# A change to a kernel

A Trainium2 kernel in Tile. Each change is traced through the code before it is run; then its result is given, and at the end why.

## The reference

~~~python
import numpy as np
import jax
import jax.numpy as jnp
def _softmax(x, axis=-1):
    return jax.nn.softmax(x, axis=axis)
def _gelu(x):
    return jax.nn.gelu(x, approximate=True)
def _silu(x):
    return jax.nn.silu(x)
def _sigmoid(x):
    return jax.nn.sigmoid(x)
def _layernorm(x, axis=-1, eps=1e-05):
    m = jnp.mean(x, axis=axis, keepdims=True)
    v = jnp.var(x, axis=axis, keepdims=True)
    return (x - m) / jnp.sqrt(v + eps)
def _scatter_add(tgt, idx, src, axis=0):
    return tgt.at[idx].add(src)
def _segment_sum(src, seg, n):
    return jax.ops.segment_sum(src, seg, n)
kernel_name = 'mk_gnn_preln_d2_gnn_r8_844b83'
def setup_inputs(seed: int=0):
    np.random.seed(seed)
    _w = jnp.asarray
    def _rec_inputs():
        import jax
        import jax.numpy as jnp
        _gk = jax.random.key(seed)
        x = -0.0002117 + 1 * jax.random.normal(jax.random.fold_in(_gk, 1), (6250, 512), jnp.float32)
        src = jax.random.randint(jax.random.fold_in(_gk, 2), (100000,), 0, 6250, jnp.int32)
        dst = jnp.minimum((6250 * jax.random.uniform(jax.random.fold_in(_gk, 3), (100000,)) ** 2.0).astype(jnp.int32), 49999)
        _o = jnp.argsort(dst, stable=True)
        src = src[_o]
        dst = dst[_o]
        edge_attr_8 = jax.random.uniform(jax.random.fold_in(_gk, 13), (100000, 8), jnp.float32, 0.0, 1)
        return (x, src, dst, edge_attr_8)
    x, src, dst, edge_attr_8 = _rec_inputs()
    def _L0_gnn_setup():
        import jax, jax.numpy as jnp
        import numpy as np
        N = 6250
        E = 100000
        IN_DIM = 512
        OUT_DIM = 64
        NUM_HEADS = 8
        NEG_SLOPE = 0.2
        key = jax.random.key(seed)
        ks = jax.random.split(key, 8)
        feat = jax.random.normal(ks[0], (N, IN_DIM), dtype=jnp.float32)
        dist = jax.random.uniform(ks[1], (E, NUM_HEADS), dtype=jnp.float32)
        src = jax.random.randint(ks[2], (E,), 0, N, dtype=jnp.int32)
        dst = jax.random.randint(ks[3], (E,), 0, N, dtype=jnp.int32)
        W = jax.random.normal(ks[4], (NUM_HEADS * OUT_DIM, IN_DIM), dtype=jnp.float32) / np.sqrt(IN_DIM)
        b = jax.random.normal(ks[5], (NUM_HEADS * OUT_DIM,), dtype=jnp.float32) * 0.01
        w_att_src = jax.random.normal(ks[6], (NUM_HEADS, OUT_DIM), dtype=jnp.float32)
        w_att_dst = jax.random.normal(ks[7], (NUM_HEADS, OUT_DIM), dtype=jnp.float32)
        return {'feat': feat, 'dist': dist, 'src': src, 'dst': dst, 'W': W, 'b': b, 'w_att_src': w_att_src, 'w_att_dst': w_att_dst}
    _L0_gnn_all = _L0_gnn_setup()
    _L0_gnn_in = {k: v for k, v in _L0_gnn_all.items() if k in ('W', 'b', 'w_att_src', 'w_att_dst')}
    del _L0_gnn_all
    def _L1_gnn_setup():
        import jax, jax.numpy as jnp
        import numpy as np
        N_NODES = 1250
        N_EDGES = 20000
        IN_DIM = 512
        OUT_DIM = 512
        LN_EPS = 1e-05
        key = jax.random.key(seed)
        k_x, k_src, k_ws, k_wn = jax.random.split(key, 4)
        x = jax.random.normal(k_x, (N_NODES, IN_DIM), dtype=jnp.float32)
        edge_src = jax.random.randint(k_src, (N_EDGES,), 0, N_NODES, dtype=jnp.int32)
        edge_dst = jnp.repeat(jnp.arange(N_NODES, dtype=jnp.int32), N_EDGES // N_NODES)
        deg = jnp.full((N_NODES,), float(N_EDGES // N_NODES), dtype=jnp.float32)
        scale = 1.0 / np.sqrt(IN_DIM)
        W_self = jax.random.normal(k_ws, (OUT_DIM, IN_DIM), dtype=jnp.float32) * scale
        W_neigh = jax.random.normal(k_wn, (OUT_DIM, IN_DIM), dtype=jnp.float32) * scale
        bias = jnp.zeros((OUT_DIM,), dtype=jnp.float32)
        gamma = jnp.ones((OUT_DIM,), dtype=jnp.float32)
        beta = jnp.zeros((OUT_DIM,), dtype=jnp.float32)
        return {'x': x, 'edge_src': edge_src, 'edge_dst': edge_dst, 'deg': deg, 'W_self': W_self, 'W_neigh': W_neigh, 'bias': bias, 'gamma': gamma, 'beta': beta}
    _L1_gnn_all = _L1_gnn_setup()
    _L1_gnn_in = {k: v for k, v in _L1_gnn_all.items() if k in ('W_self', 'W_neigh', 'bias', 'gamma', 'beta')}
    del _L1_gnn_all
    return {'x': x, 'src': src, 'dst': dst, 'edge_attr_8': edge_attr_8, 'L0_gnn_W': _L0_gnn_in['W'], 'L0_gnn_b': _L0_gnn_in['b'], 'L0_gnn_w_att_src': _L0_gnn_in['w_att_src'], 'L0_gnn_w_att_dst': _L0_gnn_in['w_att_dst'], 'L1_gnn_W_self': _L1_gnn_in['W_self'], 'L1_gnn_W_neigh': _L1_gnn_in['W_neigh'], 'L1_gnn_bias': _L1_gnn_in['bias'], 'L1_gnn_gamma': _L1_gnn_in['gamma'], 'L1_gnn_beta': _L1_gnn_in['beta']}
def reference(x, src, dst, edge_attr_8, L0_gnn_W, L0_gnn_b, L0_gnn_w_att_src, L0_gnn_w_att_dst, L1_gnn_W_self, L1_gnn_W_neigh, L1_gnn_bias, L1_gnn_gamma, L1_gnn_beta):
    import jax
    import jax.numpy as jnp
    def _L0_gnn_ref(feat, dist, src, dst, W, b, w_att_src, w_att_dst):
        import jax, jax.numpy as jnp
        import numpy as np
        N = 6250
        E = 100000
        IN_DIM = 512
        OUT_DIM = 64
        NUM_HEADS = 8
        NEG_SLOPE = 0.2
        h = jax.nn.leaky_relu(feat @ W.T + b, negative_slope=NEG_SLOPE)
        h = h.reshape(N, NUM_HEADS, OUT_DIM)
        e_src = jnp.sum(h * w_att_src, axis=-1)
        e_dst = jnp.sum(h * w_att_dst, axis=-1)
        e = jax.nn.leaky_relu(e_src[src] + e_dst[dst], negative_slope=NEG_SLOPE)
        m = jax.ops.segment_max(e, dst, num_segments=N)
        ex = jnp.exp(e - m[dst])
        s = jax.ops.segment_sum(ex, dst, num_segments=N)
        a = ex / s[dst] * dist
        msg = h[src] * a[:, :, None]
        out = jax.ops.segment_sum(msg, dst, num_segments=N)
        return out.reshape(N, NUM_HEADS * OUT_DIM)
    def _L1_gnn_ref(x, edge_src, edge_dst, deg, W_self, W_neigh, bias, gamma, beta):
        import jax, jax.numpy as jnp
        import numpy as np
        N_NODES = 1250
        N_EDGES = 20000
        IN_DIM = 512
        OUT_DIM = 512
        LN_EPS = 1e-05
        n = x.shape[0]
        h_self = jnp.einsum('nd,od->no', x, W_self)
        neigh_sum = jax.ops.segment_sum(x[edge_src], edge_dst, num_segments=n)
        neigh_mean = neigh_sum / jnp.maximum(deg, 1.0)[:, None]
        h_neigh = jnp.einsum('nd,od->no', neigh_mean, W_neigh)
        h = h_self + h_neigh + bias
        mu = jnp.mean(h, axis=-1, keepdims=True)
        var = jnp.mean(jnp.square(h - mu), axis=-1, keepdims=True)
        h = (h - mu) * jax.lax.rsqrt(var + LN_EPS)
        return h * gamma + beta
    deg = jnp.maximum(jax.ops.segment_sum(jnp.ones(dst.shape, jnp.float32), dst, num_segments=6250), 1.0)
    h = jnp.maximum(_layernorm(x, axis=-1), 0.0)
    x = x + _L0_gnn_ref(h, edge_attr_8, src, dst, L0_gnn_W, L0_gnn_b, L0_gnn_w_att_src, L0_gnn_w_att_dst)
    h = jnp.maximum(_layernorm(x, axis=-1), 0.0)
    x = x + _L1_gnn_ref(h, src, dst, deg, L1_gnn_W_self, L1_gnn_W_neigh, L1_gnn_bias, L1_gnn_gamma, L1_gnn_beta)
    return x
_drawn_inputs = setup_inputs
def setup_inputs(seed=0):
    import zlib
    import numpy as np
    out = dict(_drawn_inputs(seed))
    spreads = {'L1_gnn_bias': (0.0, 0.1), 'L1_gnn_gamma': (1.0, 0.2), 'L1_gnn_beta': (0.0, 0.1)}
    factors = {'L0_gnn_b': 8.0}
    for name, (base, spread) in spreads.items():
        noise = np.random.default_rng([zlib.crc32(name.encode()), seed]).standard_normal(out[name].shape)
        drawn = base * np.exp(spread * noise) if base else spread * noise
        out[name] = jnp.asarray(drawn.astype(out[name].dtype))
    for name, factor in factors.items():
        out[name] = (out[name] * factor).astype(out[name].dtype)
    return out
~~~

## The kernel

This version passes the check below. Parts that the changes do not touch are left out, as marked.

~~~python
from contextlib import ExitStack
import concourse.bass as bass
import concourse.tile as tile
from concourse import mybir
from concourse.bass import ds
from concourse._compat import with_exitstack
FT = mybir.dt.float32
FR = mybir.dt.float32r
I32 = mybir.dt.int32
AF = mybir.ActivationFunctionType
OP = mybir.AluOpType
AX = mybir.AxisListType
N, D, E, H = 6250, 512, 100000, 8
NT = 49
NP = 57 * 128
# ... lines 16 to 20 left out
NW = 66
# ... lines 22 to 33 left out
AW = 521
# ... lines 35 to 39 left out
def gnn_kernel(ctx, tc, x, srcp, dstp, attrp, wt0, b0, wsrc, wdst, wts, wtn, bias1, gamma1, beta1, out):
    nc = tc.nc
    V, A, G, S, P = nc.vector, nc.scalar, nc.gpsimd, nc.sync, nc.tensor
# ... lines 43 to 50 left out
    acc1_d = dram("acc1_d", [NP, D])
# ... lines 52 to 55 left out
    def bank(tag, bufs=1):
        if tag == "m":
            m_[0] ^= 1
            tag, bufs = ("b", "f")[m_[0]], 1
        return ps.tile([128, 512], FT, name="ps_" + tag, tag=tag, bufs=bufs)
    w_ = [0]
    def bank_w():
        w_[0] = (w_[0] + 1) % 3
        return bank("c") if w_[0] == 2 else bank("w", 2)
    def step(gen):
        return next(gen, None)
    pro = ExitStack()
    wp = pro.enter_context(tc.tile_pool(name="wp", bufs=1))
    A.preload_act_table_set("natural_log_exp_and_others")
# ... lines 70 to 87 left out
    for i in range(2):
        t_ = con.tile([128, H + 1], FT, name=f"rhsf{i}")
        V.tensor_copy(t_, diag)
        rhsf.append(t_)
    exs = []
    for i in range(2):
        t_ = con.tile([128, T, NQ, H + 1], FT, name=f"ex{i}")
        V.memset(t_, 1.0)
        exs.append(t_)
    edb = []
    for i in range(6):
        t_ = con.tile([128, NQ * H], FT, name=f"edb{i}")
        G.memset(t_, 0.0)
        edb.append(t_)
# ... lines 102 to 104 left out
    def pad_rows():
# ... lines 106 to 108 left out
        for acc, w in ((acc0_d, AW), (acc1_d, D)):
# ... lines 110 to 114 left out
    ones2 = con.tile([2, 128], FR, name="ones2")
    V.tensor_copy(ones2, ones[0:2, :])
    def load_rows(tmp, src, eng=A):
        b2 = tmp.tile([128, D], FT, name="tmp_b")[0:2]
        eng.dma_start(b2, bass.AP(tensor=src.tensor, offset=src.offset, ap=[[0, 2], [1, D]]))
        return b2
    def split_rows(keep, tmp, b2, name, eng=V):
        hi = tmp.tile([128, D], FR, name="tmp_hi")[0:2]
        eng.tensor_copy(hi, b2)
        lo = tmp.tile([128, D], FT, name="tmp_lo")[0:2]
        eng.tensor_tensor(out=lo, in0=b2, in1=hi.bitcast(FT), op=OP.subtract)
        eng.tensor_scalar(b2, hi.bitcast(FT), ident[0:2, 0:1], None, op0=OP.mult)
        rows = keep.tile([2, D], FR, name=name + "_rows")
        eng.tensor_scalar(lo, lo, ident[0:2, 1:2], None, op0=OP.mult)
        eng.tensor_tensor(out=rows, in0=lo, in1=b2, op=OP.add)
        return rows
    def load_weight(tmp, w, name, eng=A):
# ... lines 132 to 135 left out
    def split_weight(keep, raw, name, engs=(V, V, V, V)):
        hi = keep.tile([128, 4, D], FR, name=name + "_whi")
        lo = keep.tile([128, 4, D], FR, name=name + "_wlo")
        for k in range(4):
            A.activation(hi[:, k], raw[:, k], AF.Copy)
            engs[k].tensor_tensor(out=lo[:, k], in0=raw[:, k], in1=hi[:, k].bitcast(FT), op=OP.subtract)
        return hi, lo
    def rstd_of(pool, var, width, name, dest=None, n=None):
# ... lines 144 to 147 left out
        A.activation(y, v, AF.Ln)
        A.activation(y, y, AF.Exp, scale=-0.5)
# ... lines 150 to 172 left out
    dpool = pro.enter_context(tc.tile_pool(name="dpool", bufs=2))
    tmp = pro.enter_context(tc.tile_pool(name="tmp", bufs=1))
    sizes = [1, 3, 3, 2] + [5] * 8
    first = [sum(sizes[:g]) for g in range(len(sizes))]
    where = [(g, i) for g, n in enumerate(sizes) for i in range(n)]
# ... lines 178 to 189 left out
    for i, w in enumerate((wsrc, wdst)):
# ... lines 191 to 208 left out
    def i_convert():
        A.activation(dnf, dn, AF.Copy)
        yield
        A.activation(dpf, dp, AF.Copy)
# ... lines 213 to 228 left out
    def i_starts():
        yield
        yield
        p = bank("s")
# ... lines 233 to 240 left out
    def i_load():
        for q in range(NQ):
            sreg[q] = 0 if q == 0 else S.value_load(sint[0:1, q:q + 1], min_val=0, max_val=E)
            for t_, src, o in ((sn, srcp, 0), (dnn, dstp, 1), (dpp, dstp, 0)):
                S.dma_start(t_[:, q], src[ds(sreg[q] + o, ES)].rearrange("(f p e) -> p f e", p=98, e=128))
# ... lines 246 to 262 left out
    def i_float():
        for a_, b_ in ((dnnf, dnn), (snf, sn), (dppf, dpp)):
            for q in range(0, NQ, 2):
                A.activation(a_[:, q:q + 2], b_[:, q:q + 2], AF.Copy)
                yield
    dstt = ip.tile([128, NQ, NL], FT, name="dstt")
    def i_turn(srcs, dest, f):
        p = bank("z")
# ... lines 271 to 273 left out
        A.activation(dest[:, :, f * 98:f * 98 + 98], pv, AF.Copy)
# ... lines 275 to 305 left out
    def i_spread():
        for row, dest in ((br, bbs), (dfr, dfb)):
            p = bank("z")
# ... lines 309 to 380 left out
    def i_slot2():
        p = bank("s")
# ... lines 383 to 390 left out
        p2 = bank("z")
# ... lines 392 to 400 left out
    def i_slot3():
        p = bank("s")
# ... lines 403 to 419 left out
        p2 = bank("z")
# ... lines 421 to 478 left out
    def stats(t):
# ... lines 480 to 484 left out
        if by_act(t):
            junk = dpool.tile([128, D], FT, name="junk_a", bufs=1)
            A.activation(junk, xg[g][:, i], AF.Copy, scale=-1.0 / D, accum_out=av[:, i, 0:1])
            A.activation(junk, xg[g][:, i], AF.Square, bias=av[:, i, 0:1], accum_out=av[:, i, 1:2])
# ... lines 489 to 492 left out
        if i == n - 1:
            work.append(scales(g))
# ... lines 495 to 503 left out
    def product(pt, hi, lo, whi_, wlo_, last, stop=False):
        for k in range(4):
            for a_, w_ in ((hi, whi_), (hi, wlo_), (lo, whi_)):
                P.matmul(pt, a_[:, k], w_[:, k], start=not last[0], stop=stop and k == 3 and w_ is whi_ and a_ is lo)
                last[0] = True
    def norm(t):
        g, i = where[t]
        st["hn", t] = hn = dpool.tile([128, D], FT, name="hn")
        A.activation(hn, xg[g][:, i], AF.Identity, scale=rsg[g][:, i:i + 1], bias=nbg[g][:, i:i + 1])
    def turn(t):
        hn = st.pop(("hn", t))
        pt = bank("tb"[t % 2])
        for k in range(4):
            P.transpose(pt[:, k * 128:k * 128 + 128], hn[:, k * 128:k * 128 + 128], ident)
        hi = dpool.tile([128, 4, 128], FR, name="hi", bufs=4)
        A.activation(hi.rearrange("p k n -> p (k n)"), pt, AF.Relu)
        lo = dpool.tile([128, 4, 128], FR, name="lo", bufs=4)
        V.scalar_tensor_tensor(lo.rearrange("p k n -> p (k n)"), pt, 0.0, hi.rearrange("p k n -> p (k n)").bitcast(FT),
                               op0=OP.max, op1=OP.subtract)
        st["hl", t] = (hi, lo)
    def multiply(t):
        hi, lo = st.pop(("hl", t))
        pm = bank_w()
        last = [False]
        product(pm, hi, lo, whi, wlo, last)
        P.matmul(pm, ones2, brow0, start=False, stop=True)
        st["pm", t] = pm
    def mult(t):
        pm = st.pop(("pm", t))
        raw = dpool.tile([128, D], FT, name="raw")
        A.activation(raw, pm, AF.Copy)
# ... lines 535 to 544 left out
    def run(gen):
        for _ in gen:
            pass
# ... lines 548 to 576 left out
    for t in range(NT):
# ... lines 578 to 598 left out
        if t > 5:
            step(pads)
        if 1 <= t < NT - 3:
            step(tb)
        if t % 2 and 30 <= t < NT - 3:
            step(tb)
# ... lines 605 to 610 left out
    cb = bank("c")
# ... lines 612 to 620 left out
    lp = lay0.enter_context(tc.tile_pool(name="lp", bufs=2))
    GT, ES_, OHs, OHTs, PEN, AT, ZP, E_, PB, ET, MF, MR, NX, EX, AA, WS, WC, CS, FP, FD, RS, F9, SA, AP_ = ({} for _ in range(24))
# ... lines 623 to 637 left out
    def attr_turn(k, h):
        c, kk = divmod(k, CH)
        if kk == CH - 3 + h // 4 and (k < 0 or (c + 1) * CH < NW):
# ... lines 641 to 646 left out
            AP_[h] = pv = bank("sf"[(k - 1) % 2])[:, 0:4 * NQ * nt].rearrange("p (h t) -> p h t", h=4)
# ... lines 648 to 651 left out
    def attr_copy(k, h):
        if h in AP_:
            pv = AP_.pop(h)
            A.activation(AT[k // CH + 1][:, h:h + 4, 0:pv.shape[2]], pv, AF.Copy)
# ... lines 656 to 667 left out
    def onehot(k, bufs=5):
# ... lines 669 to 679 left out
    def carry_sel(k, dt=FT):
# ... lines 681 to 683 left out
    def front_turn(k, p):
        if p == 0:
            OHTs[k] = lp.tile([128, 2, T * 128], FT, name="oht")
        FP[k, p] = pt = bank("t")
        for j in range(njof(k)):
            P.transpose(pt[:, j * 128:j * 128 + 128], OHs[k][:, p, j].rearrange("e b n -> e (b n)"), ident)
    def front_copy(k, p):
        n = njof(k) * 128
        A.activation(OHTs[k][:, p, 0:n], FP.pop((k, p))[:, 0:n], AF.Copy)
    def front_dst(k):
        n = njof(k) * 128
        oht = OHTs.pop(k)
        ZP[k] = z = bank("z")
# ... lines 697 to 703 left out
    def soft_pick(k):
        nj = njof(k)
        ES_[k] = es = lp.tile([128, T, NQ * H], FT, name="es")
        A.activation(es[:, 0:nj].rearrange("p j (q h) -> p j q h", q=NQ),
                     GT[k][:, :, 0:nj, D:RW].rearrange("p q j h -> p j q h"), AF.Copy)
    def soft_copy(k):
        n = njof(k) * 128
        E_[k] = e = lp.tile([NQ * H, T * 128], FT, name="e")
        A.activation(e[:, 0:n], ZP[k][0:NQ * H, 0:n], AF.Copy)
# ... lines 713 to 729 left out
    def soft_turn(k, i):
        if i == 0:
            PB[k] = bank("b")
        pb = PB[k][:, 0:2 * T * NQ * H].rearrange("p (i j c) -> p i j c", i=2, j=T)
        src = (E_, MR)[i][k]
        for j in range(njof(k)):
            P.transpose(pb[:, i, j], src[:, j * 128:j * 128 + 128], ident[0:NQ * H, 0:NQ * H])
    def soft_back(k):
        ET[k] = t_ = lp.tile([128, 2, T * NQ * H], FT, name="et")
        w = njof(k) * NQ * H
        A.activation(t_[:, :, 0:w], PB[k][:, 0:2 * T * NQ * H].rearrange("p (i w) -> p i w", i=2)[:, :, 0:w], AF.Copy)
# ... lines 741 to 749 left out
    def soft_exp(k):
# ... lines 751 to 753 left out
        A.activation(ex[:, 0:nj, :, 0:H], e[:, 0:nj], AF.Exp)
# ... lines 755 to 765 left out
    def fac_leaky(k):
        FD[k] = fd = lp.tile([NQ * H, 4], FT, name="fd")
        for i, c in enumerate((MR[k - 1][:, T * 128 - 1:T * 128], MR[k][:, 0:1])):
# ... lines 769 to 772 left out
    def fac_exp(k):
        A.activation(FD[k][:, 3:4], FD[k][:, 2:3], AF.Exp)
# ... lines 775 to 779 left out
    def fac_spread(k):
        FP[k] = pv = bank("b")[:, 0:32].rearrange("p (a c) -> p a c", a=2)[:, :, 0:H + 1]
# ... lines 782 to 792 left out
    def rescale(k):
        f9 = F9.pop(k)
        WC[k] = wc = lp.tile([128, 2, AW], FT, name="wc", bufs=1)
        ws = WS[k - 1]
        V.tensor_tensor(out=wc[:, :, 0:D].rearrange("p a (h d) -> p a h d", h=H),
                        in0=ws[:, :, 0:D].rearrange("p a (h d) -> p a h d", h=H),
                        in1=f9[:, :, 0:H].unsqueeze(3).to_broadcast([128, 2, H, D // H]), op=OP.mult)
        V.tensor_tensor(out=wc[:, :, D:AW], in0=ws[:, :, D:AW], in1=f9[:, :, 0:H + 1], op=OP.mult)
    BK, SV, A2 = {}, {}, {}
# ... lines 802 to 814 left out
    def message_act(k, p, i):
# ... lines 816 to 818 left out
        elif njof(k) == T:
            q2, h0 = divmod(4 * i, H)
            for h in range(h0, h0 + 4):
                x_ = GT[k][:, 2 * p + q2, T - 1, h * 64:h * 64 + 64]
                A.activation(x_, x_, AF.Copy, scale=A2[k][:, T - 1, 2 * p + q2, h:h + 1])
    def add_up(k, p, j):
# ... lines 825 to 827 left out
        if j == 0:
            BK[p] = bank("w", 2)
            if p == 0:
                SV[k] = bank("sf"[k % 2])[:, 0:32].rearrange("p (a c) -> p a c", a=2)[:, :, 0:H + 1]
        w, sv = BK[p], SV[k]
# ... lines 833 to 839 left out
    def finish(k, p):
        w, sv = BK.pop(p), SV[k]
        if k:
            c = WC[k] if k < KR else WS[k - 1]
            P.matmul(w, CS[k][:, p], c[:, p, 0:D], start=False, stop=True, skip_group_check=True)
            P.matmul(sv[:, p], CS[k][:, p], c[:, p, D:AW], start=False, stop=True, skip_group_check=True)
        BK[k, p] = w
        if p:
            GT.pop(k)
    def evac(k, p):
        w, sv = BK.pop((k, p)), SV[k]
        if p == 0:
            WS[k] = lp.tile([128, 2, AW], FT, name="ws")
        A.activation(WS[k][:, p, 0:D], w, AF.Copy)
        if p:
            A.activation(WS[k][:, :, D:AW], sv, AF.Copy)
            for d_ in (OHs, EX, AA, A2, SV, WC, CS):
                d_.pop(k, None)
            WS.pop(k - 2, None)
    acc_st = {}
    def store(k, p, acc, width):
        for q2 in range(2):
            q = 2 * p + q2
            if k % GRP[q] == GRP[q] - 1 or k == NW - 1:
                i_ = S.dma_start(acc[ds(base(k, q), M), :], WS[k][64 * q2:64 * q2 + 64, p, 0:width])
                for qq in range(q):
                    if (k, qq) in acc_st:
                        tc.declare_no_dep(i_.ins, acc_st[k, qq].ins, reason="rows of another stream")
                acc_st[k, q] = i_
                S.nop()
            if k + 5 < NW:
                base(k + 5, q)
    late0, late1, DONE = [], [], []
    def apart(i_, s, others):
        if s in LATE:
            for o in others:
                tc.declare_no_dep(i_.ins, o.ins, reason="rows of another slot")
            others.append(i_)
            S.nop()
    def slot_load(s, r=None):
        if r is None:
            r = S.value_load(tab[0:1, s:s + 1], min_val=0, max_val=NP - 128)
        sa = lp.tile([128, AW], FT, name="sa0")
        S.dma_start(sa, acc0_d[ds(r, 128), :])
        sx = lp.tile([128, D], FT, name="sx", bufs=3) if s + 1 != LATE[0] else keep[:, LATES]
        S.dma_start(sx, x[ds(r, 128), :])
        SA[s] = (r, sa, sx)
    def residual(s, sa, sx, engs=(V, V)):
        sa3 = sa[:, 0:D].rearrange("p (h d) -> p h d", h=H)
# ... lines 889 to 894 left out
        engs[1].tensor_tensor(out=sx, in0=sx, in1=sa[:, 0:D], op=OP.add)
        yield
    def slot_run(s, engs=(V, V)):
        r, sa, sx = SA.pop(s)
        V.tensor_scalar(slc[:, s, 0:H + 1], sa[:, D:AW], 1.0, None, op0=OP.max)
# ... lines 900 to 902 left out
        yield from residual(s, sa, sx, engs)
# ... lines 904 to 912 left out
        A.activation(sx, sx, AF.Relu, scale=y, bias=slc[:, s, 10:11])
        if s + 1 == LATE[0]:
            DONE.append((r, sx))
        else:
            S.dma_start(h1_d[ds(r, 128), :], sx)
    def none():
        return iter(())
# ... lines 920 to 923 left out
    def when(k, f, *a):
        if 0 <= k < NW:
            f(k, *a)
    def later(f, end=NW):
        return lambda k, *a: f(k, *a) if 0 < k < end else None
    def evac1(k):
        evac(k, 1)
        for p in range(2):
            store(k, p, acc0_d, AW)
# ... lines 933 to 937 left out
    LATE = list(range(NS - LATES, NS))
    STEPS = dict(
        FT0=(3, front_turn, 0), FT0c=(3, front_copy, 0), FT1=(2, front_turn, 1), FT1c=(2, front_copy, 1),
        FD=(2, front_dst), EC=(2, soft_pick), SS=(2, soft_src), EZ=(2, soft_copy), SCF=(2, max_before), NX=(2, max_ahead),
# ... lines 942 to 949 left out
        EV0=(0, evac0), EV1=(-1, evac1), OH=(3, onehot), CS=(0, later(carry_sel)))
# ... lines 951 to 959 left out
    last = none()
    ROW = {}
    for k in range(-4, NW + 1):
        sl_ = slot_run(slot(k - 3)) if slot(k - 3) is not None and slot(k - 3) not in LATE else none()
        c, kk = divmod(k, CH)
        when(k + 4, load_edges)
# ... lines 966 to 969 left out
        for name in ORDER:
            if name[0:2] == "AT":
                (attr_copy if name[3:] else attr_turn)(k, 4 * int(name[2]))
            elif name == "S":
                step(sl_)
            elif name == "L":
                step(last)
            else:
                d, f, *a = STEPS[name]
                when(k + d, f, *a)
# ... lines 980 to 982 left out
        last = sl_
        if k >= -1:
            when(k + NB, gather)
    run(last)
# ... lines 987 to 991 left out
                for q2 in range(2):
                    c = k * T + j
                    G.indirect_dma_start(out=g_[:, q2, j, :], out_offset=None, in_=h1_d[0:NT * 128, :],
                                         in_offset=bass.IndirectOffsetOnAxis(ap=idx[:, 2 * p + q2, c:c + 1], axis=0))
    lay1 = ExitStack()
    wp1 = ctx.enter_context(tc.tile_pool(name="wp1", bufs=1))
    g1 = lay1.enter_context(tc.tile_pool(name="gp1", bufs=5))
    own1 = wp1.tile([128, LATES, D], FT, name="own1")
    small = lay1.enter_context(tc.tile_pool(name="small1", bufs=5))
    with tc.tile_pool(name="tmp1", bufs=len(LATE)) as lp, tc.tile_pool(name="raw1", bufs=1) as tmp:
        for i, s_ in enumerate(LATE):
            sa = lp.tile([128, AW], FT, name="sa0")
            S.dma_start(sa, acc0_d[ds(ROW[s_], 128), :])
            SA[s_] = (ROW[s_], sa, keep[:, i])
        for r, hs in DONE:
            S.dma_start(h1_d[ds(r, 128), :], hs)
        DONE.clear()
        raws = [load_weight(tmp, w, n_, S) for w, n_ in ((wts, "ws1"), (wtn, "wn1"))]
        b1_2 = load_rows(tmp, bias1, S)
        gb = wp1.tile([128, 2, D], FT, name="gb")
        for i, v in enumerate((gamma1, beta1)):
            S.dma_start(gb[:, i], bass.AP(tensor=v.tensor, offset=v.offset, ap=[[0, 128], [1, D]]))
        LT = [dict(s=s_) for s_ in LATE]
        def late(f, i):
            if 0 <= i < LATES:
                f(LT[i], i)
        def late_ones(v, i):
            c = slc[:, v["s"], 0:H + 1]
            V.tensor_scalar(c, SA[v["s"]][1][:, D:AW], 1.0, None, op0=OP.max)
            V.reciprocal(c, c)
        def late_mult(v, i):
            _, sa, sx = SA[v["s"]]
            if i % 3 == 2:
                for h in range(H):
                    c = slice(h * 64, h * 64 + 64)
                    A.activation(sa[:, c], sa[:, c], AF.Copy, scale=slc[:, v["s"], h:h + 1])
            else:
                step(residual(v["s"], sa, sx, (G, G)))
        def late_add(v, i):
            _, sa, sx = SA[v["s"]]
            (V if i in (0, 1, 3, 6) else G).tensor_tensor(out=sx, in0=sx, in1=sa[:, 0:D], op=OP.add)
        def late_stats(v):
            s6 = lp.tile([128, 6], FT, name="s6_0")
            V.bn_stats(s6, SA[v["s"]][2])
            yield True
            v["mv"] = lp.tile([128, 2], FT, name="mv_0")
            V.bn_aggr(v["mv"], s6)
            yield True
            v["gen"] = rstd_of(lp, v["mv"][:, 1:2], 1, "s0", slc[:, v["s"], 9:10])
            step(v["gen"])
            yield True
        def late_root(v, i):
            step(v["gen"])
        def late_newton(v):
            for _ in v["gen"]:
                yield True
            c = slc[:, v["s"]]
            V.scalar_tensor_tensor(c[:, 10:11], v["mv"][:, 0:1], -1.0, c[:, 9:10], op0=OP.mult, op1=OP.mult)
            yield True
        def late_relu(v, i):
            r, sa, sx = SA.pop(v["s"])
            c = slc[:, v["s"]]
            A.activation(sa[:, 0:D], sx, AF.Relu, scale=c[:, 9:10], bias=c[:, 10:11])
            apart(S.dma_start(h1_d[ds(r, 128), :], sa[:, 0:D]), v["s"], late0)
        for i in range(-3, LATES + 2):
            late(late_ones, i + 3)
            for j in (i + 2, i + 3):
                if (j == i + 2) == (j % 3 != 2):
                    late(late_mult, j)
            late(late_add, i)
            a, b = (f(LT[j]) if 0 <= j < LATES else none() for f, j in ((late_stats, i), (late_newton, i - 1)))
            while step(a) or step(b):
                step(b)
            late(late_root, i)
            late(late_relu, i - 1)
        for k in range(3):
            gather1(k)
        wsh, wsl = split_weight(wp1, raws[0], "ws1")
        wnh, wnl = split_weight(wp1, raws[1], "wn1")
        rows1 = split_rows(wp1, tmp, b1_2, "b1")
# ... lines 1072 to 1082 stand in the diff
    def finish1(k, p):
        w = BK.pop(p)
# ... lines 1085 to 1097 stand in the diff
        lo = lp.tile([128, D], FR, name=f"clo{p}", bufs=1)
        V.tensor_copy(hi, WS[k][:, p])
        V.tensor_tensor(out=lo, in0=WS[k][:, p], in1=hi.bitcast(FT), op=OP.subtract)
        HL[k, p] = (hi, lo)
    def slot1_load(s, r=None):
        if r is None:
            r = S.value_load(tab[0:1, s:s + 1], min_val=0, max_val=NP - 128)
        s0 = lp.tile([128, D], FT, name="s0_1")
        S.dma_start(s0, acc0_d[ds(r, 128), 0:D])
        sx = lp.tile([128, D], FT, name="sx1", bufs=4)
        S.dma_start(sx, x[ds(r, 128), :])
        SA[s] = (r, s0, sx)
    OWN = {}
    def own_load(s):
        r = S.value_load(tab[0:1, s:s + 1], min_val=0, max_val=NP - 128)
        hs = lp.tile([128, D], FT, name="hs")
        S.dma_start(hs, h1_d[ds(r, 128), :])
        SA[s] = (r, hs)
    def own_place(s):
        n = s - LATE[0]
# ... lines 1118 to 1140 stand in the diff
    def slot1_pre(s):
        r, s0, sx = SA.pop(s)
        yield from residual(s, s0, sx)
        if s in OWN:
            SA[s] = (r, None, sx)
            yield
            return
        hs = lp.tile([128, D], FT, name="hs")
        A.activation(hs, sx, AF.Relu, scale=slc[:, s, 9:10], bias=slc[:, s, 10:11])
        SA[s] = (r, hs, sx)
        yield
    def slot1_sums(s):
        r, hs, sx = SA.pop(s)
        sa = lp.tile([128, D], FT, name="sa")
        S.dma_start(sa, acc1_d[ds(r, 128), :])
        SA[s] = (r, hs, sx, sa)
    def slot1_mean(s):
        sa = SA[s][3]
        if s not in OWN:
# ... lines 1160 to 1171 stand in the diff
            product(pm, *parts[0], wsh, wsl, last)
        yield
        product(pm, *parts[-1], wnh, wnl, last, s in OWN)
        if s not in OWN:
            P.matmul(pm, ones2, rows1, start=False, stop=True)
        yield
        if s in OWN:
            o = lp.tile([128, D], FT, name="o1")
            V.scalar_tensor_tensor(o, pm, slc[:, s, 8:9], OWN[s], op0=OP.mult, op1=OP.add)
            pm = o
        s6 = lp.tile([128, 6], FT, name="s6_1")
        V.bn_stats(s6, pm)
        yield
        mv = lp.tile([128, 2], FT, name="mv_1")
        V.bn_aggr(mv, s6)
        yield
        y = yield from rstd_of(lp, mv[:, 1:2], 1, "s1")
        nb = lp.tile([128, 1], FT, name="nb1")
        V.scalar_tensor_tensor(nb, mv[:, 0:1], -1.0, y, op0=OP.mult, op1=OP.mult)
        yield
        o = pm if s in OWN else lp.tile([128, D], FT, name="o1")
        A.activation(o, pm, AF.Identity, scale=y, bias=nb)
        eng = G if LATE[0] - 2 <= s < LATE[0] else V
        eng.tensor_tensor(out=sx, in0=sx, in1=gb[:, 1], op=OP.add)
        yield
        eng.tensor_tensor(out=o, in0=o, in1=gb[:, 0], op=OP.mult)
        eng.tensor_tensor(out=o, in0=o, in1=sx, op=OP.add)
        DONE.append((r, o))
        yield
    def put_out():
        for r, o in DONE:
            S.dma_start(out[ds(r, 128), :], o)
        DONE.clear()
    NLATE = len(LATE)
    LT = {}
    PIECES = []
    def piece():
        if not PIECES:
            t_ = g1.tile([128, 2, T, D], FT, name="g")
            PIECES.extend(t_[:, j // T, j % T] for j in range(2 * T))
        return PIECES.pop(0)
    def late_sums(i):
        s = LATE[i]
        r = S.value_load(tab[0:1, s:s + 1], min_val=0, max_val=NP - 128)
        y, sx = piece(), keep[:, i]
        S.dma_start(y, acc1_d[ds(r, 128), :])
        LT[i] = dict(s=s, r=r, y=y, sx=sx)
    def late_beta(i):
        G.tensor_tensor(out=LT[i]["sx"], in0=LT[i]["sx"], in1=gb[:, 1], op=OP.add)
    def late_turn(i):
        v = LT[i]
        v["hi"], v["lo"] = parts_of(i % 2)
        v["pt"] = pt = bank("tz"[i % 2])
        for k in range(4):
            P.transpose(pt[:, k * 128:k * 128 + 128], v["y"][:, k * 128:k * 128 + 128], ident)
        A.activation(v["hi"].rearrange("p k n -> p (k n)"), pt, AF.Copy)
    def late_low(i):
        v = LT[i]
        V.tensor_tensor(out=v["lo"].rearrange("p k n -> p (k n)"), in0=v["pt"],
                        in1=v["hi"].rearrange("p k n -> p (k n)").bitcast(FT), op=OP.subtract)
    def late_product(i):
        v = LT[i]
        v["pm"] = bank("w", 2)
        product(v["pm"], v["hi"], v["lo"], wnh, wnl, [False], True)
    def late_stats(i):
        if not 0 <= i < NLATE:
            return
        v = LT[i]
        V.scalar_tensor_tensor(v["y"], v["pm"], slc[:, v["s"], 8:9], OWN[v["s"]], op0=OP.mult, op1=OP.add)
        yield True
        s6 = small.tile([128, 6], FT, name="s6_1")
        V.bn_stats(s6, v["y"])
        yield True
        v["mv"] = mv = small.tile([128, 2], FT, name="mv_1")
        V.bn_aggr(mv, s6)
        v["rs"] = small.tile([128, 1], FT, name="rs1")
        v["gen"] = rstd_of(small, mv[:, 1:2], 1, "s1", v["rs"])
        yield True
        step(v["gen"])
        yield True
    def late_root(i):
        step(LT[i]["gen"])
    def late_newton(i):
        if not 0 <= i < NLATE:
            return
        v = LT[i]
        for _ in v["gen"]:
            yield True
        nb = small.tile([128, 1], FT, name="nb1")
        V.scalar_tensor_tensor(nb, v["mv"][:, 0:1], -1.0, v["rs"], op0=OP.mult, op1=OP.mult)
        v["nb"] = nb
        yield True
    def late_norm(i):
        v = LT[i]
        A.activation(v["y"], v["y"], AF.Identity, scale=v["rs"], bias=v["nb"])
    def late_end(i):
        v = LT.pop(i)
        (V if i == NLATE - 1 else G).tensor_tensor(out=v["y"], in0=v["y"], in1=gb[:, 0], op=OP.mult)
        (V if i > 2 else G).tensor_tensor(out=v["y"], in0=v["y"], in1=v["sx"], op=OP.add)
        apart(S.dma_start(out[ds(v["r"], 128), :], v["y"]), v["s"], late1)
    def late(f, i):
        if 0 <= i < NLATE:
            f(i)
    breg.clear()
    for k in range(5):
        for q in range(NQ):
            base(k, q)
    def at(w, f):
        if slot(w) is not None:
            return f(slot(w))
        return none()
    free = [k for k in range(1, NW) if slot(k - 2) is None]
# ... lines 1284 to 1290 stand in the diff
        early(k - 1, slot1_sums)
# ... lines 1292 to 1347 stand in the diff
    for i in range(NLATE):
        late_beta(i)
    for i in range(-1, NLATE + 4):
        late(late_turn, i + 1)
        late(late_norm, i - 4)
        late(late_low, i + 1)
        late(late_product, i)
        late(late_root, i - 2)
        if i < 1:
            for _ in range(2 if i < 0 else 9):
                step(last)
        if i < 2:
            for _ in range(0 if i < 0 else 9 if i < 1 else 9):
                step(sl_)
        if i == 1:
            put_out()
        a, b = late_stats(i - 1), late_newton(i - 3)
        while step(a) or step(b):
            step(b)
        late(late_end, i - 4)
    lay1.close()
    order.close()
    lp = ctx.enter_context(tc.tile_pool(name="lp2", bufs=2))
    fv = nc.values_load(flag[0:1, 0:1], min_val=0, max_val=1)
    with tc.If(fv > 0):
        NE = -(-E // 128)
        mx_d = dram("mx_d", [NT * 128, H])
        rows = lp.tile([128, AW], FT, name="grow", bufs=1)
        V.memset(rows, 0.0)
        low = lp.tile([128, H], FT, name="glow", bufs=1)
        V.memset(low, -BIG)
        with tc.For_i(0, NT * 128, 128) as r:
            S.dma_start(acc0_d[ds(r, 128), :], rows)
            S.dma_start(acc1_d[ds(r, 128), :], rows[:, 0:D])
            S.dma_start(mx_d[ds(r, 128), :], low)
        def fetch(dest, table, ix):
            G.indirect_dma_start(out=dest, out_offset=None, in_=table,
                                 in_offset=bass.IndirectOffsetOnAxis(ap=ix, axis=0))
        def put(table, ix, src):
            G.indirect_dma_start(out=table, out_offset=bass.IndirectOffsetOnAxis(ap=ix, axis=0), in_=src, in_offset=None)
        def ends(r):
            ix = lp.tile([128, 2], I32, name="gix")
            S.dma_start(ix[:, 0:1], srcp[ds(r, 128)].rearrange("(p o) -> p o", o=1), allow_slow_non_contiguous=True)
            S.dma_start(ix[:, 1:2], dstp[ds(r + 1, 128)].rearrange("(p o) -> p o", o=1), allow_slow_non_contiguous=True)
            V.tensor_scalar(ix[:, 1:2], ix[:, 1:2], NT * 128 - 1, None, op0=OP.min)
            df = lp.tile([128, 1], FT, name="gdf")
            V.tensor_copy(df, ix[:, 1:2])
            pt = bank("t")
            P.transpose(pt[:, 0:128], df.to_broadcast([128, 128]), ident)
            eq = lp.tile([128, 128], FT, name="geq")
            V.tensor_scalar(eq, pt[:, 0:128], df, None, op0=OP.is_equal)
            return ix, eq
        def logit(ix):
            hg = lp.tile([128, RW], FT, name="ghg")
            fetch(hg, h0_d, ix[:, 0:1])
            e = lp.tile([128, H], FT, name="ge")
            fetch(e, ed_d, ix[:, 1:2])
            V.tensor_tensor(out=e, in0=e, in1=hg[:, D:RW], op=OP.add)
            V.scalar_tensor_tensor(e, e, 0.2, e, op0=OP.mult, op1=OP.max)
            return hg, e
        def add_rows(acc, ix, eq, src, width):
            cur = lp.tile([128, AW], FT, name="gcur")
            fetch(cur[:, 0:width], acc, ix[:, 1:2])
            w = bank("w", 2)
            P.matmul(w, eq, src[:, 0:D], start=True, stop=True)
            V.tensor_tensor(out=cur[:, 0:D], in0=cur[:, 0:D], in1=w, op=OP.add)
            if width > D:
                w2 = bank("s")
                P.matmul(w2[:, 0:width - D], eq, src[:, D:width], start=True, stop=True)
                V.tensor_tensor(out=cur[:, D:width], in0=cur[:, D:width], in1=w2[:, 0:width - D], op=OP.add)
            put(acc, ix[:, 1:2], cur[:, 0:width])
        with tc.For_i(0, NE * 128, 128) as r:
            ix, eq = ends(r)
            hg, e = logit(ix)
            pen = lp.tile([128, 128], FT, name="gpen")
            V.tensor_scalar(pen, eq, BIG, -BIG, op0=OP.mult, op1=OP.add)
            mh = lp.tile([128, H], FT, name="gmh")
            et = lp.tile([128, 128], FT, name="get")
            for h in range(H):
                pz = bank("z")
# ... lines 1428 to 1434 left out
        with tc.For_i(0, NE * 128, 128) as r:
            ix, eq = ends(r)
# ... lines 1437 to 1441 left out
            A.activation(ms_[:, D:D + H], e, AF.Exp)
# ... lines 1443 to 1450 left out
        with tc.For_i(0, NT * 128, 128) as r:
            slot_load(NS, r)
            run(slot_run(NS))
        with tc.For_i(0, NE * 128, 128) as r:
            ix, eq = ends(r)
            hg = lp.tile([128, D], FT, name="ghh")
            fetch(hg, h1_d, ix[:, 0:1])
            add_rows(acc1_d, ix, eq, hg, D)
        with tc.For_i(0, NT * 128, 128) as r:
            slot_load(NS, r)
            run(slot_run(NS))
            slot1_load(NS, r)
            run(slot1_pre(NS))
            slot1_sums(NS)
            slot1_mean(NS)
            run(slot1_run(NS))
            put_out()
_INS = ["x", "srcp", "dstp", "attrp", "wt0", "b0", "wsrc", "wdst", "wts", "wtn", "bias1", "gamma1", "beta1"]
def layout(x, src, dst, edge_attr_8, L0_gnn_W, L0_gnn_b, L0_gnn_w_att_src, L0_gnn_w_att_dst, L1_gnn_W_self,
# ... lines 1470 to 1472 left out
    src, dst = np.asarray(src), np.asarray(dst)
    return dict(
        x=np.pad(np.asarray(x), ((0, NP - N), (0, 0))),
        srcp=np.pad(src, (0, PADE - E)),
# ... lines 1477 to 1493 left out
~~~

## The check

Each version is built for the chip and then run in the instruction-level simulator with its race detector on. The run must end, and the outputs must be finite and agree with the reference within bounds. A version can fail by a data race, a semaphore race, a deadlock, NaN or inf, wrong values, a read of memory that it has not written, or a refusal by the build. The simulator fills memory that was never written with NaN and refuses most reads of bytes that still belong to an earlier tile. Tile gives a tile its slot at its first write; tiles of one tag take their slots in the order in which the code first writes them, while other ready work may be reordered; a deadlock over slots is found when the kernel is built. The race detector takes semaphore waits and drains, with what follows from them, as order. Queue order serves between TensorE's matmuls and transposes, except in the row-tile case below; on another engine it does not order a compute instruction's write after an earlier compute instruction's read, whatever the distance. It also counts as data races, when nothing orders them, two engines on one PSUM bank and 32-partition quadrant, reads included; two matmuls from different row tiles of one tiling mode into one bank and quadrant; and two Pool instructions in which different Q7 cores both read or both write the same 16 partitions, the cores being counted from each operand's start partition. A wait on an engine's compute instruction covers its earlier compute instructions. Most reads of SBUF or PSUM bytes last written under another tensor's name are refused, padding included.

## Change 1, to the kernel above

~~~diff
--- before.py
+++ after.py
@@ -1072,11 +1072,15 @@
     lp = lay1.enter_context(tc.tile_pool(name="lp1", bufs=2))
     WS.clear()
     HL = {}
+    s_ = [0]
+    def bank_s():
+        s_[0] = (s_[0] + 1) % 3
+        return bank("s") if s_[0] == 0 else bank("w", 2)
     def add_up1(k, p, j):
         if j >= njof(k):
             return
         if j == 0:
-            BK[p] = bank("w", 2)
+            BK[p] = bank_s()
         for q2 in range(2):
             P.matmul(BK[p][64 * q2:64 * q2 + 64, :], OHs[k][:, p, j, q2], GT[k, p][:, q2, j, :], start=(j == 0),
                      stop=False, skip_group_check=True)
@@ -1085,13 +1089,17 @@
         if k:
             for part in HL.pop((k - 1, p)):
                 P.matmul(w, CS[k][:, p], part, start=False, stop=True, skip_group_check=True)
-        if p == 0:
-            WS[k] = lp.tile([128, 2, D], FT, name="ws")
-        A.activation(WS[k][:, p], w, AF.Copy)
+        BK[k, p] = w
         GT.pop((k, p))
         if p:
             OHs.pop(k)
             CS.pop(k, None)
+    def evac1_(k, p):
+        if p == 0:
+            WS[k] = lp.tile([128, 2, D], FT, name="ws")
+        A.activation(WS[k][:, p], BK.pop((k, p)), AF.Copy)
+        store(k, p, acc1_d, D)
+        if p:
             WS.pop(k - 2, None)
     def carry_split(k, p):
         hi = lp.tile([128, D], FR, name=f"chi{p}", bufs=1)
@@ -1118,23 +1126,28 @@
         return own1[:, n] if n >= 0 else keep[:, LATES] if n == -1 else attrs[:, (n + 3) * D:(n + 4) * D]
     def own_run(s):
         r, hs = SA.pop(s)
+        pt = turn_on(hs, "t")
+        yield
+        yield
         hi, lo = parts_of(0)
-        turned(hs, "t", hi, lo)
-        yield
+        halves(pt, hi, lo)
         yield
         pm = bank("m", 2)
         product(pm, hi, lo, wsh, wsl, [False])
         P.matmul(pm, ones2, rows1, start=False, stop=True)
         yield
+        yield
         OWN[s] = own = own_place(s)
         A.activation(own, pm, AF.Copy)
         yield
     def parts_of(i):
         return [lp.tile([128, 4, 128], FR, name=f"{n_}{i}", bufs=1) for n_ in ("hi", "lo")]
-    def turned(src, tag, hi, lo):
+    def turn_on(src, tag):
         pt = bank(tag)
         for k in range(4):
             P.transpose(pt[:, k * 128:k * 128 + 128], src[:, k * 128:k * 128 + 128], ident)
+        return pt
+    def halves(pt, hi, lo):
         A.activation(hi.rearrange("p k n -> p (k n)"), pt, AF.Copy)
         V.tensor_tensor(out=lo.rearrange("p k n -> p (k n)"), in0=pt, in1=hi.rearrange("p k n -> p (k n)").bitcast(FT),
                         op=OP.subtract)
@@ -1160,12 +1173,15 @@
             A.activation(sa, sa, AF.Copy, scale=slc[:, s, 8:9])
     def slot1_run(s):
         r, hs, sx, sa = SA.pop(s)
-        parts = []
-        for i, (src, tag) in enumerate(((hs, "t"), (sa, "z"))):
+        pts, parts = [], []
+        for src, tag in ((hs, "t"), (sa, "z")):
             if src is not None:
-                parts.append(parts_of(i))
-                turned(src, tag, *parts[-1])
+                pts.append(turn_on(src, tag))
             yield
+        for i, pt in enumerate(pts):
+            parts.append(parts_of(i))
+            halves(pt, *parts[-1])
+        yield
         pm = bank("m", 2)
         last = [False]
         if s not in OWN:
@@ -1284,7 +1300,7 @@
     own_at = dict(zip(free, [*LATE, *range(NS - LATES - 3, NS - LATES)]))
     def early(w, f):
         return at(w, f) if slot(w) not in LATE else none()
-    last = none()
+    last, ends = none(), none()
     for k in range(-1, NW - 1):
         if k + 1 in own_at:
             own_load(own_at[k + 1])
@@ -1292,56 +1308,60 @@
         early(k, slot1_load)
         sl_ = own_run(own_at[k]) if k in own_at else early(k - 2, slot1_run)
         pre = early(k, slot1_pre)
+        when(k - 1, evac1_, 0)
+        step(sl_)
         when(k, add_up1, 0, 0)
+        step(ends)
+        when(k - 1, carry_split, 0)
         step(last)
-        if k > 0:
-            carry_split(k - 1, 1)
+        step(ends)
         when(k, add_up1, 0, 1)
+        step(ends)
+        when(k + 1, onehot, 3)
+        step(ends)
         step(last)
+        step(ends)
         when(k, add_up1, 0, 2)
+        step(ends)
         when(k, finish1, 0)
-        when(k, store, 0, acc1_d, D)
+        step(sl_)
+        run(ends)
+        put_out()
+        when(k - 1, evac1_, 1)
+        when(k, add_up1, 1, 0)
+        when(k - 1, carry_split, 1)
+        when(k + 1, carry_sel, FR)
+        when(k, add_up1, 1, 1)
+        early(k - 1, slot1_mean)
+        when(k, add_up1, 1, 2)
+        step(sl_)
+        run(pre)
+        when(k, finish1, 1)
         step(last)
-        step(last)
-        when(k, add_up1, 1, 0)
-        step(last)
-        step(sl_)
-        when(k + 1, onehot, 3)
-        step(last)
-        step(last)
-        when(k, add_up1, 1, 1)
-        when(k, carry_split, 0)
-        step(last)
-        step(sl_)
-        step(last)
-        when(k, add_up1, 1, 2)
-        step(last)
-        when(k, finish1, 1)
-        when(k, store, 1, acc1_d, D)
-        when(k + 1, carry_sel, FR)
-        run(last)
-        put_out()
-        early(k - 1, slot1_mean)
-        run(pre)
-        last = sl_
+        last, ends = sl_, last
         if k >= 0:
             when(k + 3, gather1)
-    carry_split(NW - 2, 1)
     k = NW - 1
     early(k - 1, slot1_sums)
     sl_ = early(k - 2, slot1_run)
+    evac1_(k - 1, 0)
+    carry_split(k - 1, 0)
+    evac1_(k - 1, 1)
+    carry_split(k - 1, 1)
     for p in range(2):
         for j in range(T):
             add_up1(k, p, j)
         finish1(k, p)
-        store(k, p, acc1_d, D)
+        evac1_(k, p)
     for i in range(NLATE):
         late_sums(i)
+    step(sl_)
     step(last)
     step(sl_)
     step(last)
     step(sl_)
-    step(last)
+    run(ends)
+    put_out()
     step(last)
     step(sl_)
     step(sl_)
~~~

### Trace

1. The diff, hunk by hunk.
 - Hunk 1: new `s_` counter and `bank_s`; `BK[p]` rotates over the two `w` banks and the `s` bank.
 - Hunk 2: `finish1` only parks the bank in `BK[k, p]`; new `evac1_` allocates `WS[k]`, copies PSUM to it and calls `store(k, p, acc1_d, D)`.
 - Hunk 3: `turned` splits into `turn_on` (transposes, tags `t`, `z`) and `halves` (`hi0/lo0`, `hi1/lo1`); `own_run` gains yields.
 - Hunk 4: `slot1_run` does both transposes, then the halves, one more yield in all.
 - Hunk 5: new name `ends`, beside `last`.
 - Hunk 6: the loop is reordered; `evac1_(k - 1, ·)`, and with it the store to `acc1_d`, runs in iteration k. The tail follows suit.

2. Names. `s_` served earlier as a loop variable in `for i, s_ in enumerate(LATE)`, but that loop is over before `s_ = [0]`, and the comprehension over `LATE` has its own scope. `ends` is later rebound by `def ends(r)` in the `tc.If` block, after its last use as a generator. Both close.

3. Banks. Calls to `bank_s` give w, w, s, w, w, s. For k=0: (0,0) w, (0,1) w; k=1: (1,0) s, (1,1) w. `evac1_(0, 0)` and `evac1_(0, 1)` both stand ahead of `add_up1(1, 1, 0)`, so the bank reused by (1,1) has been read in program order. The printed tags are b, f, c, w×2, s, t, z, which is eight banks of 2 KiB. This closes: no third tile waits on a later reader.

4. Carry. `finish1(k, 0)` pops `HL[(k-1, 0)]`, set by `when(k - 1, carry_split, 0)` earlier in the same iteration, after `evac1_(k-1, 0)`. For p=1, `carry_split(k-1, 1)` stands ahead of `finish1(k, 1)`. At k=0 `when(-1, …)` does nothing and `if k:` skips the pop. In the tail, both splits for NW-2 are issued before the last windows. `chi0`/`clo0` have one buffer, and their previous reader, `finish1(k-1, 0)`, is in the previous iteration. It closes.

5. `WS` has tag `ws`, two slots. `WS[k]` and `WS[k-1]` live; `WS.pop(k - 2)` follows. The slot of `WS[k-2]` was read by its stores and splits in iteration k-1. It closes.

6. Does the longer pipeline overrun `sx1`, with `bufs=4`? A slot of window w loads `sx` in iteration w, runs as `sl_` in w+2, as `last` in w+3, as `ends` in w+4. In iteration w+4, `slot1_load` takes a fifth tile while `ends` still has to add the first. The DMA on S waits. The work left in `ends` is on V, A and G plus the PSUM bank already filled, and needs nothing issued on S after that DMA; `put_out` follows. It is a stall, not a cycle.

7. `hi0/lo0`, one buffer. `halves` is the third `step(sl_)`, and by then `last` has taken two or more steps, its self and neighbour products. `pm` alternates b and f; the one held by `ends` is read before the next-but-one product. Closed.

8. Who writes `acc1_d` before it is read? The head of iteration k holds `early(k - 1, slot1_sums)`, context that the diff does not move. It issues `S.dma_start(sa, acc1_d[ds(r, 128), :])` for `slot(k-1)`.
 Before: iteration k-1 ended with `when(k, store, 1, acc1_d, D)`, so every store of windows 0..k-1 was issued before that read. After: the stores of window k-1 come from `when(k - 1, evac1_, 0)` and `when(k - 1, evac1_, 1)` in iteration k, below the read. Trip k=10: the read for `slot(9)` is issued, then `store(9, 0)` and `store(9, 1)`. Only windows 0..8 are in DRAM.
 Tile derives order from program order, so the store becomes a write after the read and nothing waits for it. The Trainium skill on DMA says that a DMA which reads what another wrote must wait on that one's semaphore; here the wanted writer is not even an earlier one.

9. Does `slot(w)` need window w itself? Its definition, lines 936 to 937, and the making of `tab` are left out. Two printed facts bear on it. The old order put the sums just after the stores of window w, with no window to spare if the schedule is tight. In layer 0, `evac1` runs at distance -1 and `slot_run` takes `slot(k - 3)`; `sx` has `bufs=3` and `sa0` two, which fits a load in iteration w+2 with stores done through w. The loading line is left out too, so this is consistent with tightness and does not prove it. `r` is read from `tab` at run time, so the rows are probably fitted to the actual streams.

10. What would the early read return? `acc1_d` is otherwise touched by `pad_rows` only, as far as printed. A store covers `M` rows at `base(k, q)`, so some rows of the next window may already hold zeros or partial sums, and others hold nothing. In the last quarter of `dst`, drawn as 6250·u², there are about 8 to 11 edges per row. If `T` is 3, which 66 windows on four streams suggests, a window of 384 edges spans some 36 to 48 rows. Two windows pass the 64 rows that one store of `WS[k][64 * q2:64 * q2 + 64]` writes. The rows past it would then be unwritten DRAM, so NaN; rows inside it would be finite but short of their sum.

11. Tail. `early(NW-2, slot1_sums)` also precedes `evac1_(NW-2, ·)`, but no `slot1_run` for that slot follows, so it is likely empty or LATE. The LATE slots read in `late_sums`, after the last `evac1_`, and are sound. Steps left for `last`: 3 in its own iteration, 3 in the printed tail, 11 in the final loop. They appear ample, though `rstd_of` is partly left out.

12. Weighing. Banks, carries, slots and names hold. The store-to-sums order has turned round by one window while `slot1_sums` kept its place. Unless the slot schedule keeps a spare window, which the unprinted lines would have to show, the sums read rows not yet stored. The first sign would be unwritten rows of `acc1_d`, with wrong sums as the next possibility and NaN downstream. The forecast is a failure by a read of unwritten memory, with real doubt because of the hidden schedule.

Verdict before the run: it reads memory that it has not written, or goes out of bounds (chance of passing: 40 in 100).

### Result

The version produced NaN or inf.

~~~text
NonfiniteError: acc1_d has 5120 nan elements, 7.8125%
~~~

## Why change 1 failed

Another version passed the same check. Against the failing version:

~~~diff
--- before.py
+++ after.py
@@ -1304,11 +1304,11 @@
     for k in range(-1, NW - 1):
         if k + 1 in own_at:
             own_load(own_at[k + 1])
-        early(k - 1, slot1_sums)
         early(k, slot1_load)
         sl_ = own_run(own_at[k]) if k in own_at else early(k - 2, slot1_run)
         pre = early(k, slot1_pre)
         when(k - 1, evac1_, 0)
+        early(k - 2, slot1_mean)
         step(sl_)
         when(k, add_up1, 0, 0)
         step(ends)
@@ -1328,11 +1328,11 @@
         run(ends)
         put_out()
         when(k - 1, evac1_, 1)
+        early(k - 1, slot1_sums)
         when(k, add_up1, 1, 0)
         when(k - 1, carry_split, 1)
         when(k + 1, carry_sel, FR)
         when(k, add_up1, 1, 1)
-        early(k - 1, slot1_mean)
         when(k, add_up1, 1, 2)
         step(sl_)
         run(pre)
@@ -1342,11 +1342,12 @@
         if k >= 0:
             when(k + 3, gather1)
     k = NW - 1
-    early(k - 1, slot1_sums)
     sl_ = early(k - 2, slot1_run)
     evac1_(k - 1, 0)
     carry_split(k - 1, 0)
     evac1_(k - 1, 1)
+    early(k - 1, slot1_sums)
+    early(k - 2, slot1_mean)
     carry_split(k - 1, 1)
     for p in range(2):
         for j in range(T):
~~~

The message names `acc1_d`. 5120 is 7.8125% of 65536, which is 128 × 512: one `S.dma_start(sa, acc1_d[ds(r, 128), :])`, with ten whole rows of 512 NaN if the elements fill rows.

Before the change, iteration k-1 ended its stores with `when(k, store, 1, acc1_d, D)`, ahead of `early(k - 1, slot1_sums)` at the head of iteration k. The change moved `store` into `evac1_`, called as `when(k - 1, evac1_, ·)` in iteration k, below that read. So the sums of `slot(k - 1)` are read before window k-1 is stored. Tile takes dependencies from program order, so the store becomes a later write and the read waits for nothing. Rows still unwritten hold the simulator's NaN.

The rule comes from the code (the order of the two calls) and the message; the slot table, `M` and `GRP` are not printed.

The passing version removes the early call and puts `early(k - 1, slot1_sums)` after `when(k - 1, evac1_, 1)`, with the same order in the tail. Program order then puts the store first, a cure. `slot1_mean` moves to `early(k - 2, slot1_mean)`, one iteration after its load and still ahead of the first `step(sl_)`.

A chip would be harmed too: it would read old DRAM bytes in place of the sums. Not run.

The trace in hindsight. The cause was right: the trace expected a read of rows of `acc1_d` not yet stored, and the message reports those rows as NaN. Step 8 decided it.

One step is false. Step 10 says `acc1_d` "is otherwise touched by `pad_rows` only, as far as printed"; the `tc.If` branch also writes it, by `S.dma_start(acc1_d[ds(r, 128), :], rows[:, 0:D])` and `add_rows`. Those writes come after the loop, so they supply nothing to the early read.

The result settles the doubt of step 9: the schedule keeps no spare window for at least one slot. Step 9 rested on the left-out `slot` and `tab`, step 10 on a guessed `T` and the left-out `M` and `GRP`, and step 11 partly on `rstd_of`. No second fault was named.

To carry over. When a change delays a store to DRAM by one loop iteration, check every read of that tensor whose place stays put: the read must still come after the store in program order, because Tile orders only what the code writes first.
